# A change to a kernel

A Trainium2 kernel in raw Bass. Each change is traced through the code before it is run; then its result is given, and at the end why.

## The inputs

From the reference program:

~~~python
kernel_name = 'mk_macaron_d1_jaxref_r8_d6e7a3'
_drawn_inputs = setup_inputs
def setup_inputs(seed: int=0):
    np.random.seed(seed)
    _w = jnp.asarray
    def _L0_attn_setup():
        import jax, jax.numpy as jnp
        import numpy as np
        C = 128
        H = 16
        K = 2
        B, N = (4, 512)
        def _heads(t):
            shp = t.shape
            d = shp[-1] // H
            t = t.reshape(shp[:-1] + (H, d))
            return jnp.swapaxes(t, -2, -3)
        key = jax.random.key(seed)
        ks_ = jax.random.split(key, 12)
        s = 1.0 / np.sqrt(C)
        inp = {'x': jax.random.normal(ks_[0], (B, N, C), dtype=jnp.float32), 'Wq': jax.random.normal(ks_[1], (C, C), dtype=jnp.float32) * s, 'bq': jnp.zeros((C,), dtype=jnp.float32), 'Wk': jax.random.normal(ks_[2], (K, C, C), dtype=jnp.float32) * s, 'bk': jnp.zeros((K, C), dtype=jnp.float32), 'Wv': jax.random.normal(ks_[3], (K, C, C), dtype=jnp.float32) * s, 'bv': jnp.zeros((K, C), dtype=jnp.float32), 'Wo': jax.random.normal(ks_[4], (C, C), dtype=jnp.float32) * s, 'bo': jnp.zeros((C,), dtype=jnp.float32), 'ln_g': jnp.ones((C,), dtype=jnp.float32), 'ln_b': jnp.zeros((C,), dtype=jnp.float32)}
        return inp
    _L0_attn_in = _L0_attn_setup()
    def _L0_ffn_setup():
        import jax, jax.numpy as jnp
        import numpy as np
        B, T, DIM = (2, 256, 128)
        H, DH, E, K = (16, 64, 8, 2)
        key = jax.random.key(seed)
        ks = jax.random.split(key, 7)
        s = 0.02
        return {'x': jax.random.normal(ks[0], (B, T, DIM), jnp.float32), 'Wq': jax.random.normal(ks[1], (H, DH, DIM), jnp.float32) * s, 'Wk': jax.random.normal(ks[2], (H, DH, DIM), jnp.float32) * s, 'Wv': jax.random.normal(ks[3], (E, DH, DIM), jnp.float32) * s, 'Ws': jax.random.normal(ks[4], (H, E, DIM), jnp.float32) * s, 'Wd': jax.random.normal(ks[5], (H, E, DIM), jnp.float32) * s, 'Wo': jax.random.normal(ks[6], (E, DIM, DH), jnp.float32) * s}
    _L0_ffn_in = _L0_ffn_setup()
    _d = {'L0_attn_x': _L0_attn_in['x'], 'L0_attn_Wq': _L0_attn_in['Wq'], 'L0_attn_bq': _L0_attn_in['bq'], 'L0_attn_Wk': _L0_attn_in['Wk'], 'L0_attn_bk': _L0_attn_in['bk'], 'L0_attn_Wv': _L0_attn_in['Wv'], 'L0_attn_bv': _L0_attn_in['bv'], 'L0_attn_Wo': _L0_attn_in['Wo'], 'L0_attn_bo': _L0_attn_in['bo'], 'L0_attn_ln_g': _L0_attn_in['ln_g'], 'L0_attn_ln_b': _L0_attn_in['ln_b'], 'L0_ffn_Wq': _L0_ffn_in['Wq'], 'L0_ffn_Wk': _L0_ffn_in['Wk'], 'L0_ffn_Wv': _L0_ffn_in['Wv'], 'L0_ffn_Ws': _L0_ffn_in['Ws'], 'L0_ffn_Wd': _L0_ffn_in['Wd'], 'L0_ffn_Wo': _L0_ffn_in['Wo']}
    _x0 = _d['L0_attn_x']
    _d['L0_attn_x'] = jax.random.normal(jax.random.fold_in(jax.random.key(seed), 1), (32, 256, 128), dtype=_x0.dtype)
    del _x0
    return _d
def setup_inputs(seed=0):
    import zlib
    import numpy as np
    out = dict(_drawn_inputs(seed))
    spreads = {'L0_attn_bq': (0.0, 0.1),
     'L0_attn_bk': (0.0, 0.614),
     'L0_attn_bv': (0.0, 0.597),
     'L0_attn_bo': (0.0, 0.1),
     'L0_attn_ln_g': (1.0, 0.2),
     'L0_attn_ln_b': (0.0, 0.1)}
    factors = {'L0_ffn_Wq': 8.0,
     'L0_ffn_Wk': 8.0,
     'L0_ffn_Wv': 4.11,
     'L0_ffn_Ws': 5.856,
     'L0_ffn_Wd': 6.32,
     'L0_ffn_Wo': 4.148}
    for name, (base, spread) in spreads.items():
        noise = np.random.default_rng([zlib.crc32(name.encode()), seed]).standard_normal(out[name].shape)
        drawn = base * np.exp(spread * noise) if base else spread * noise
        out[name] = jnp.asarray(drawn.astype(out[name].dtype))
    for name, factor in factors.items():
        out[name] = (out[name] * factor).astype(out[name].dtype)
    return out
~~~

## The kernel

This version passes the check below. Parts that the changes do not touch are left out, as marked.

~~~python
from contextlib import ExitStack
import concourse.bass as bass
from concourse import mybir
F32 = mybir.dt.float32
F32R = mybir.dt.float32r
BF16 = mybir.dt.bfloat16
ALU = mybir.AluOpType
ACT = mybir.ActivationFunctionType
AX_X = mybir.AxisListType.X
P = 128
EPS = 1e-5
BANKS = 4
XRING = 10
LOWEST = -3.0e38
LEAD = 7
PICKS = 13
SHARES = 4
MASKS = 4
def macaron_kernel(nc, x, WqT, WkT, WvT, WgT, WoT, aWq, aWkv, aWo, b_q, b_kv, b_k, b_o, ln_g, ln_b,
                   ident_d, diagv_d, diago_d, ramp_d, heads_d, out):
    NSEQ, T, C = x.shape
    NT = T // P
    E, DH = WoT.shape[1], WoT.shape[0]
    H = WqT.shape[1] // DH
    QSCALE = float(DH) ** -0.5
    SSCALE = (1.0 / 512.0) ** 2
    assert C == P and 2 * DH == P and T == 2 * P and H == 16 and E == 8 and NSEQ >= LEAD
    ctx = ExitStack()
    with ctx:
        def sb(name, shape, dtype=F32):
            return ctx.enter_context(nc.sbuf_tensor(name, shape, dtype))
        def semaphore(name):
            return ctx.enter_context(nc.semaphore(name))
        def dram(name, shape):
            return nc.dram_tensor(name, shape, F32, kind="Internal").ap()
# ... lines 36 to 41 left out
        wq = sb("wq", [P, 2, H * DH], F32R)
        wk = sb("wk", [P, 2, H * DH], F32R)
        wv = sb("wv", [P, 2, E * DH], F32R)
        wg = sb("wg", [P, 2, H * 2 * E], F32R)
# ... lines 46 to 55 left out
        power = sb("power", [P, NT])
        X = sb("X", [P, XRING, NT, C])
        XN = sb("XN", [P, NT, C])
        XT = sb("XT", [P, 3, 2, T], F32R)
        STAT = sb("STAT", [P, 3, NT, 6])
        MV = sb("MV", [P, 3, NT, 2])
        RSTD = sb("RSTD", [P, 3, NT])
        QK = sb("QK", [P, 2, 2, T])
        NMAX = sb("NMAX", [P, 2, 2, NT])
        PB = sb("PB", [P, 2, 2, NT, T])
        PT = sb("PT", [P, 4, NT, T])
        SUM = sb("SUM", [P, 2, NT, H])
        V = sb("V", [P, 2, H, NT, DH])
        GS = sb("GS", [P, 2 * H * NT, E])
        GM = sb("GM", [P, 2 * H * NT, E])
        EQ = sb("EQ", [P, 2 * H * NT, E], BF16)
        FW = sb("FW", [P, 2 * H * NT, E], BF16)
        F1 = sb("F1", [P, 2 * H * NT, E], BF16)
        F2 = sb("F2", [P, 2 * H * NT, E], BF16)
        MAXV = sb("MAXV", [P, 2, 2 * H * NT])
        MAXR = sb("MAXR", [P, 2 * H * NT], BF16)
        SG = sb("SG", [P, 2, H * NT])
        T1 = sb("T1", [P, H * NT, E])
        T2 = sb("T2", [P, H * NT, E])
        MIX = sb("MIX", [P, E, NT, H])
        MASK = sb("MASK", [P, MASKS, H * NT, E], BF16)
        RSUM = sb("RSUM", [P, H * NT])
        MASKR = sb("MASKR", [P, H, NT, E])
        PJ = sb("PJ", [P, E, NT, DH])
        PR = sb("PR", [P, 8, NT * DH])
        MT = sb("MT", [P, 8, NT * H])
        BT = sb("BT", [P, 16, 8, H])
        VM = sb("VM", [P, 2, 4, 2, NT * DH])
        AO = sb("AO", [P, 2, 4 * NT * DH])
        AR = sb("AR", [P, 16, NT * DH])
        MASKT = sb("MASKT", [P, 16, NT * E])
        MB = sb("MB", [P, 32, E, 8])
        OT = sb("OT", [P, E, P])
        AXN = sb("AXN", [P, NT, C + 1])
        AXT = sb("AXT", [P, T])
        GRAM = sb("GRAM", [P, C + 1])
        GK = sb("GK", [P, 2 * C])
        KSUM = sb("KSUM", [P, 2])
        SV = sb("SV", [P, 2, C])
        S0 = sb("S0", [P, C])
        ST = sb("ST", [P, C])
        AQ = sb("AQ", [P, T])
        AA = sb("AA", [P, NT, C])
        AAN = sb("AAN", [P, NT, C])
        AAT = sb("AAT", [P, T])
# ... lines 106 to 110 left out
        psS = ctx.enter_context(nc.psum_tensor("psS", [P, 2, 2, NT, T], F32))
        psT = ctx.enter_context(nc.psum_tensor("psT", [P, BANKS, 512], F32))
# ... lines 113 to 121 left out
        NPASS = len(order)
        total = 4 * NPASS
        QUARTERS = range(-12, total + 6)
        nth = {}
# ... lines 126 to 128 left out
        attn_pass = {a: p for p, a in nth.items()}
        def runs(p):
            return 0 <= p < NPASS
        def attends(p):
            return runs(p) and order[p][1]
        def works(n):
            return 0 <= n < total
        def items_of(n):
# ... lines 137 to 145 left out
                items.append(("product", n - 1))
            if r == 2 and runs(p - 1):
                items += [("expand", p - 1, b) for b in range(2)]
            if works(n + 1):
                items += [("qk", 2 * n + 2), ("qk", 2 * n + 3)]
            if r == 0:
                if runs(p + 2):
# ... lines 153 to 159 left out
                    items.append(("expert", p + 2, 1))
                if attends(p - 3):
                    items.append(("attn_out", p - 3))
            if r == 2:
                if runs(p + 3):
                    items.append(("xturn", p + 3))
                if attends(p - 2):
                    items += [("attn_x", p - 2), ("attn_gram", p - 2)]
            if r == 3:
                if runs(p + 3):
                    items.append(("gates", p + 3))
# ... lines 171 to 181 left out
        s_const = semaphore("s_const")
        s_late = semaphore("s_late")
        s_x = [semaphore(f"s_x{i}") for i in range(XRING)]
        s_out = [semaphore(f"s_out{i}") for i in range(XRING)]
        s_full = [semaphore(f"s_full{i}") for i in range(BANKS)]
        s_free = [semaphore(f"s_free{i}") for i in range(BANKS)]
        s_value = [semaphore(f"s_value{i}") for i in range(2)]
        s_vw = [semaphore(f"s_vw{i}") for i in range(2)]
        s_aow = [semaphore(f"s_aow{i}") for i in range(2)]
        s_bt = [semaphore(f"s_bt{i}") for i in range(2)]
        s_mb = [semaphore(f"s_mb{i}") for i in range(2)]
        (s_whi, s_split, s_resid, s_power, s_score, s_max, s_exp, s_stat, s_rstd, s_xn, s_xhi,
         s_pick, s_share, s_sig, s_mixw, s_mt, s_pjw, s_pr, s_rsum, s_maskr, s_maskw, s_maskt, s_ar,
         s_astat, s_arstd, s_axn, s_bstat, s_brstd, s_bxn, s_st0, s_ksum, s_one, s_xa) = (semaphore(name) for name in (
             "s_whi", "s_split", "s_resid", "s_power", "s_score", "s_max", "s_exp", "s_stat", "s_rstd", "s_xn", "s_xhi",
             "s_pick", "s_share", "s_sig", "s_mixw", "s_mt", "s_pjw", "s_pr", "s_rsum", "s_maskr", "s_maskw", "s_maskt", "s_ar",
             "s_astat", "s_arstd", "s_axn", "s_bstat", "s_brstd", "s_bxn", "s_st0", "s_ksum", "s_one", "s_xa"))
        def bank(*item):
            return psT[:, place[item] % BANKS, :]
        def wait_full(eng, *item):
            if item in place:
                eng.wait_ge(s_full[place[item] % BANKS], place[item] // BANKS + 1)
        def wait_freed(eng, *item):
            if item in place:
                eng.wait_ge(s_free[place[item] % BANKS], place[item] // BANKS + 1)
        def wait_vacant(eng, *item):
            if place[item] >= BANKS:
                eng.wait_ge(s_free[place[item] % BANKS], place[item] // BANKS)
        def full(*item):
            return s_full[place[item] % BANKS]
        def freed(*item):
            return s_free[place[item] % BANKS]
        def wait_x(eng, p):
            s, first = order[p]
            if first:
                eng.wait_ge(s_x[s % XRING], 16 * (s // XRING + 1))
            else:
                eng.wait_ge(s_xa, s + 1)
        def x_of(p):
            return X[:, order[p][0] % XRING]
        def x_rows(t, s):
            return t[s].rearrange("(p n) c -> p (n c)", n=NT)
# ... lines 224 to 238 left out
            def store_values(q, half):
                for a in range(2):
                    wait_freed(eng, "values", q, half, a)
                eng.dma_start(Vd[q % 2].rearrange("(k q x) -> q k x", q=P, x=NT * DH)[:, 8 * half:8 * half + 8, :],
                              VM[:, half].rearrange("p g a x -> p (g a) x")).then_inc(s_vw[half], 16)
            def load_values(q, half):
                rows = slice(64 * half, 64 * half + 64)
                eng.wait_ge(s_split, 4)
                eng.wait_ge(s_vw[half], 16 * (q + 1))
                wait_full(eng, "product", 4 * (q - 2) + 3)
                eng.dma_start(V[rows, q % 2].rearrange("p h n d -> p (h n d)"),
                              Vd[q % 2].rearrange("(p x) -> p x", p=P)[rows]).then_inc(s_value[q % 2], 16)
# ... lines 251 to 326 left out
        def tensor_program(eng):
            def scores(n, ab):
                wait_freed(eng, "qk", 2 * n + ab)
                if n >= 1:
                    eng.wait_ge(s_exp, 8 * (n - 1) + 4 * ab + 4)
                for it in range(NT):
                    for j in range(2):
                        own = slice(64 * j, 64 * j + 64)
                        last = eng.matmul(psS[:, ab, j, it, :], QK[own, ab, 0, it * P:(it + 1) * P], QK[own, ab, 1, :], start=True, stop=True)
                last.then_inc(s_score)
            def values(q, half):
                wait_vacant(eng, "values", q, half, 0)
                wait_vacant(eng, "values", q, half, 1)
                eng.wait_ge(s_bt[half], q + 1)
                eng.wait_ge(s_pr, 16 * (q + 1))
                for k in range(8):
                    for u in range(2):
                        for a in range(2):
                            rows = slice(64 * a, 64 * a + 64)
                            last = eng.matmul(bank("values", q, half, a)[64 * u:64 * u + 64, k * DH:(k + 1) * DH],
                                              BT[rows, 8 * half + k, 4 * u:4 * u + 4].rearrange("p t h -> p (t h)"),
                                              PR[rows, 4 * half + k // NT, k % NT * DH:(k % NT + 1) * DH], start=True, stop=True)
                            if k == 7 and u == 1:
                                last.then_inc(full("values", q, half, a))
# ... lines 351 to 361 left out
            def product(m):
# ... lines 363 to 366 left out
                M = bank("product", m)
# ... lines 368 to 376 left out
            def expand(q, b):
                wait_vacant(eng, "expand", q, b)
                if b == 0:
                    eng.wait_ge(s_ar, 16 * (q + 1))
                eng.wait_ge(s_mb[b], q + 1)
                for k in range(8):
                    for i in range(NT):
                        dst = bank("expand", q, b)[64 * i:64 * i + 64].rearrange("p (e k) -> p e k", e=E)
                        last = eng.matmul(dst[:, :, 8 * k:8 * k + 8], AR[:, 8 * b + k, i * DH:(i + 1) * DH], MB[:, 2 * (8 * b + k) + i, :, :],
                                          start=True, stop=True)
                last.then_inc(full("expand", q, b))
            def split_mm(dst, left, right):
                eng.matmul(dst, left(0), right(0), start=True, stop=False)
                eng.matmul(dst, left(0), right(1), start=False, stop=False)
                return eng.matmul(dst, left(1), right(0), start=False, stop=True)
            def project(m):
                q, i = divmod(m, 8)
                wait_vacant(eng, "qk", m)
                if i == 0:
                    eng.wait_ge(s_split, 4)
                    wait_freed(eng, "xturn", q)
                M = bank("qk", m)
                split_mm(M[:, 0:T], lambda c: wq[:, c, i * P:(i + 1) * P], lambda c: XT[:, q % 3, c, :])
                split_mm(M[:, T:2 * T], lambda c: wk[:, c, i * P:(i + 1) * P], lambda c: XT[:, q % 3, c, :]).then_inc(full("qk", m))
            def turn(n, t):
                ab, j = divmod(t, 2)
                wait_vacant(eng, "turn", n, t)
                eng.wait_ge(s_exp, 8 * n + 2 * t + 2)
                M = bank("turn", n, t)
                for it in range(NT):
                    for jt in range(NT):
                        last = eng.transpose(M[:, jt * T + it * P:jt * T + (it + 1) * P], PB[:, ab, j, it, jt * P:(jt + 1) * P], ident[:, :])
                last.then_inc(full("turn", n, t))
            def turn_rows(dst, source):
                eng.transpose(dst[:, 0:P], source[:, 0, :], ident[:, :])
                return eng.transpose(dst[:, P:2 * P], source[:, 1, :], ident[:, :])
            for n in QUARTERS:
# ... lines 414 to 425 left out
                if r == 2 and runs(p - 1):
                    expand(p - 1, 0)
                    expand(p - 1, 1)
                if works(n + 1):
                    project(2 * n + 2)
                    project(2 * n + 3)
                if r in (0, 1) and runs(p + 2):
                    q = p + 2
                    wait_vacant(eng, "expert", q, r)
                    split_mm(bank("expert", q, r), lambda c: XT[:, q % 3, c, r * P:(r + 1) * P], lambda c: wv[:, c, :]).then_inc(full("expert", q, r))
                if r == 0 and attends(p - 3):
                    q = p - 3
                    M = bank("attn_state", q)
                    wait_vacant(eng, "attn_state", q)
                    wait_freed(eng, "attn_keys", q)
                    for k in range(2):
                        last = eng.matmul(M[:, k * C:(k + 1) * C], GK[:, k * C:(k + 1) * C], awkv[:, (2 + k) * C:(3 + k) * C], start=True, stop=True)
                    last.then_inc(full("attn_state", q))
                    wait_vacant(eng, "attn_q", q)
                    wait_freed(eng, "attn_x", q)
                    eng.matmul(bank("attn_q", q)[:, 0:T], awq[:, :], AXT[:, :]).then_inc(full("attn_q", q))
                if r == 0 and attends(p - 4):
                    q = p - 4
                    M = bank("attn_w", q)
                    wait_vacant(eng, "attn_w", q)
                    wait_freed(eng, "attn_turn", q)
                    eng.matmul(M[:, 0:C], AAT[:, 0:P], awo[:, :])
                    eng.matmul(M[:, C:2 * C], AAT[:, P:2 * P], awo[:, :]).then_inc(full("attn_w", q))
                if r == 1 and attends(p - 3):
                    q = p - 3
                    M = bank("attn_out", q)
                    wait_vacant(eng, "attn_out", q)
                    wait_freed(eng, "attn_q", q)
                    eng.wait_ge(s_st0, 3 * nth[q] + 3)
                    eng.matmul(M[:, 0:C], AQ[:, 0:P], ST[:, :])
                    eng.matmul(M[:, C:2 * C], AQ[:, P:2 * P], ST[:, :]).then_inc(full("attn_out", q))
                if r == 2 and runs(p + 3):
                    q = p + 3
                    wait_vacant(eng, "xturn", q)
                    eng.wait_ge(s_const, 80)
                    eng.wait_ge(s_xn, 2 * q + 2)
                    turn_rows(bank("xturn", q), XN).then_inc(full("xturn", q))
                if r == 2 and attends(p - 2):
                    q = p - 2
                    wait_vacant(eng, "attn_x", q)
                    eng.wait_ge(s_axn, 2 * nth[q] + 2)
                    turn_rows(bank("attn_x", q), AXN[:, :, 0:C]).then_inc(full("attn_x", q))
                    wait_vacant(eng, "attn_gram", q)
                    eng.wait_ge(s_one, 1)
                    for t in range(NT):
                        last = eng.matmul(bank("attn_gram", q)[:, 0:C + 1], AXN[:, t, 0:C], AXN[:, t, :], start=t == 0, stop=t == NT - 1)
                    last.then_inc(full("attn_gram", q))
                if r == 3 and runs(p + 3):
                    q = p + 3
                    M = bank("gates", q)
                    wait_vacant(eng, "gates", q)
                    eng.wait_ge(s_split, 4)
                    wait_freed(eng, "xturn", q)
                    for it in range(NT):
                        last = split_mm(M[:, it * T:(it + 1) * T], lambda c: XT[:, q % 3, c, it * P:(it + 1) * P], lambda c: wg[:, c, :])
                    last.then_inc(full("gates", q))
                if r == 3 and attends(p - 3):
                    q = p - 3
                    wait_vacant(eng, "attn_turn", q)
                    eng.wait_ge(s_bxn, 2 * nth[q] + 2)
                    turn_rows(bank("attn_turn", q), AAN).then_inc(full("attn_turn", q))
                if r == 3 and attends(p - 2):
                    q = p - 2
                    M = bank("attn_keys", q)
                    eng.wait_ge(s_resid, 5)
                    wait_vacant(eng, "attn_keys", q)
                    wait_freed(eng, "attn_gram", q)
                    eng.matmul(M[:, 0:2 * C], GRAM[:, 0:C], awkv[:, 0:2 * C], start=True, stop=True)
# ... lines 499 to 505 left out
        def vector_program(eng):
            rows = 2 * H * NT
            shape = [P, rows, E]
            def largest(k, values):
                eng.tensor_reduce(MAXV[:, k, :], values, AX_X, ALU.max).then_inc(s_pick)
            def equal(k, values, at):
                eng.wait_ge(s_pick, at)
                eng.tensor_tensor(EQ[:, :, :], values, MAXV[:, k, :].unsqueeze(2).to_broadcast(shape), ALU.is_equal).then_inc(s_pick)
            def weigh(at):
                eng.wait_ge(s_pick, at)
                eng.tensor_tensor(FW[:, :, :], EQ[:, :, :], rampb[:, :].unsqueeze(1).to_broadcast(shape), ALU.mult).then_inc(s_pick)
            def highest(at):
                eng.wait_ge(s_pick, at)
                eng.tensor_reduce(MAXR[:, :], FW[:, :, :], AX_X, ALU.max).then_inc(s_pick)
            def first(chosen, at):
                eng.wait_ge(s_pick, at)
                eng.tensor_tensor(chosen, FW[:, :, :], MAXR[:, :].unsqueeze(2).to_broadcast(shape), ALU.is_equal).then_inc(s_pick)
            def statistics(s, base, k, source):
                for t in range(NT):
                    eng.bn_stats(STAT[:, k, t, :], source[:, t, :]).then_inc(s)
                for t in range(NT):
                    eng.wait_ge(s, base + t + 1)
                    eng.bn_aggr(MV[:, k, t, :], STAT[:, k, t, :]).then_inc(s)
# ... lines 529 to 538 left out
            for n in QUARTERS:
# ... lines 540 to 555 left out
                        eng.scalar_tensor_tensor(xs, bank("output", p - 2, it)[:, 0:C], 0.5, xs, ALU.mult, ALU.add).then_inc(freed("output", p - 2, it))
# ... lines 557 to 575 left out
                if works(n - 1):
                    m = n - 1
                    wait_full(eng, "product", m)
                    if m >= 2:
                        eng.wait_ge(s_aow[m % 2], 16 * (m // 2))
                    eng.tensor_copy(AO[:, m % 2, :], bank("product", m)).then_inc(freed("product", m))
                if r == 0 and runs(q):
                    wait_freed(eng, "gates", q)
                    largest(0, GS[:, :, :])
                    equal(0, GS[:, :, :], at + 1)
                if r == 1 and attends(p - 2):
                    wait_freed(eng, "output", p - 2, 0)
                    wait_freed(eng, "output", p - 2, 1)
                    statistics(s_astat, 4 * nth[p - 2], 1, x_of(p - 2))
                if r == 1 and runs(q):
                    eng.wait_ge(s_pick, at + 5)
                    eng.scalar_tensor_tensor(GM[:, :, :], F1[:, :, :], LOWEST, GS[:, :, :], ALU.mult, ALU.add).then_inc(s_pick)
                if r == 2 and runs(q):
                    equal(1, GM[:, :, :], at + 7)
                if r == 3 and runs(q):
                    eng.wait_ge(s_pick, at + 12)
                    eng.reciprocal(SG[:, :, :], SG[:, :, :]).then_inc(s_pick)
                if r == 0 and attends(p - 3):
                    M = bank("attn_state", p - 3)
                    wait_full(eng, "attn_state", p - 3)
                    a = nth[p - 3]
                    for k in range(2):
                        eng.wait_ge(s_ksum, a + 1)
                        step = eng.scalar_tensor_tensor(SV[:, k, :], bkv[:, (2 + k) * C:(3 + k) * C], KSUM[:, k:k + 1], M[:, k * C:(k + 1) * C], ALU.mult, ALU.add)
                        step.then_inc(s_st0 if k == 0 else freed("attn_state", p - 3))
                    eng.wait_ge(s_st0, 3 * a + 1)
                    eng.scalar_tensor_tensor(S0[:, :], SV[:, 0, :], SSCALE, headmask[:, :], ALU.mult, ALU.mult).then_inc(s_st0)
                    eng.wait_ge(s_st0, 3 * a + 2)
                    wait_freed(eng, "attn_state", p - 3)
                    eng.tensor_tensor(ST[:, :], SV[:, 1, :], S0[:, :], ALU.mult).then_inc(s_st0)
                if r == 0 and attends(p - 4):
                    xs = x_of(p - 4).rearrange("p n c -> p (n c)")
                    wait_full(eng, "attn_w", p - 4)
                    eng.tensor_tensor(xs, bank("attn_w", p - 4)[:, 0:NT * C], xs, ALU.add).then_inc(freed("attn_w", p - 4))
                if r == 2 and runs(p + 3):
                    dst = XT[:, (p + 3) % 3]
                    eng.wait_ge(s_xhi, p + 4)
                    eng.tensor_tensor(dst[:, 1, :], bank("xturn", p + 3)[:, 0:T], dst[:, 0, :].bitcast(F32), ALU.subtract).then_inc(freed("xturn", p + 3))
                if r == 0 and runs(q):
                    weigh(at + 2)
                if r == 2 and runs(q):
                    weigh(at + 8)
                if r == 3 and attends(p - 2):
                    M = bank("attn_keys", p - 2)
                    wait_full(eng, "attn_keys", p - 2)
                    if nth[p - 2] > 0:
                        wait_full(eng, "attn_state", attn_pass[nth[p - 2] - 1])
                    eng.scalar_tensor_tensor(KSUM[:, :], bk[:, :], float(T), M[:, 2 * C:2 * C + 2], ALU.mult, ALU.add).then_inc(s_ksum)
                    wait_freed(eng, "attn_gram", p - 2)
                    eng.scalar_tensor_tensor(GK[:, :], bkv[:, 0:2 * C], GRAM[:, C:C + 1], M[:, 0:2 * C], ALU.mult, ALU.add).then_inc(freed("attn_keys", p - 2))
                if works(n):
                    for t in (1, 3):
                        wait_full(eng, "turn", n, t)
                        wait_full(eng, "product", n - 1)
                        eng.tensor_copy(PT[:, t].rearrange("p n t -> p (n t)"), bank("turn", n, t)).then_inc(freed("turn", n, t))
        @block.scalar
        def scalar_program(eng):
            eng.dma_start(ident[:], ident_d).then_inc(s_const, 16)
            eng.dma_start(raw_k, WkT).then_inc(s_const, 16)
            eng.dma_start(raw_v, WvT).then_inc(s_const, 16)
            eng.wait_ge(s_const, 80)
            for weights, w in ((raw_g, wg), (raw_q, wq), (raw_k, wk), (raw_v, wv)):
                eng.activation(w[:, 0, :], weights, ACT.Copy, scale=QSCALE if w is wq else 1.0).then_inc(s_whi)
            def exponentials(n, ab):
                p, r = divmod(n, 4)
                eng.wait_ge(s_max, 2 * n + ab + 1)
                wait_full(eng, "turn", n - 1, 2 * ab + 1)
                if r == 0 and ab == 0 and p >= 2:
                    eng.wait_ge(s_maskr, p - 1)
                for j in range(2):
                    for it in range(NT):
                        head = 4 * r + 2 * ab + j
                        eng.activation(PB[:, ab, j, it, :], psS[:, ab, j, it, :], ACT.Exp, bias=NMAX[:, ab, j, it:it + 1],
                                       accum_out=SUM[:, p % 2, it, head:head + 1]).then_inc(s_exp)
            def copy_values(q, half):
                if q >= 1:
                    eng.wait_ge(s_vw[half], 16 * q)
                for a in range(2):
                    wait_full(eng, "values", q, half, a)
                    eng.activation(VM[:, half, :, a, :], bank("values", q, half, a).rearrange("p (g x) -> p g x", g=4), ACT.Copy).then_inc(freed("values", q, half, a))
            for n in QUARTERS:
                p, r = divmod(n, 4)
# ... lines 663 to 671 left out
                    copy_values(p + 1, 0)
                if r == 3 and runs(p + 1):
                    copy_values(p + 1, 1)
                if works(n):
                    exponentials(n, 1)
                if r == 2 and runs(p - 1):
                    for b in range(2):
                        wait_full(eng, "expand", p - 1, b)
                        wait_full(eng, "output", p - 2, 0)
                        wait_full(eng, "output", p - 2, 1)
                        eng.activation(OT[:, :, 64 * b:64 * b + 64], bank("expand", p - 1, b).rearrange("p (e k) -> p e k", e=E), ACT.Copy).then_inc(freed("expand", p - 1, b))
                if works(n + 1):
                    for ab in range(2):
                        m = 2 * n + 2 + ab
                        wait_full(eng, "qk", m)
                        if n >= 0:
                            eng.wait_ge(s_score, 2 * n + ab + 1)
                        eng.activation(QK[:, ab, :, :].rearrange("p k t -> p (k t)"), bank("qk", m), ACT.Copy).then_inc(freed("qk", m))
                if r in (0, 1) and runs(p + 2):
                    q = p + 2
                    wait_full(eng, "expert", q, r)
                    if q >= 1:
                        eng.wait_ge(s_pjw, 16 * q)
                    eng.activation(PJ[:, :, r, :], bank("expert", q, r).rearrange("p (e d) -> p e d", e=E), ACT.Copy).then_inc(freed("expert", q, r))
                if r == 0 and attends(p - 3):
                    q = p - 3
                    wait_full(eng, "attn_q", q)
                    if nth[q] > 0:
                        wait_full(eng, "attn_out", attn_pass[nth[q] - 1])
                    eng.activation(AQ[:, :], bank("attn_q", q)[:, 0:T], ACT.Identity, bias=bq[:, 0:1]).then_inc(freed("attn_q", q))
                if r == 1 and attends(p - 3):
                    q = p - 3
                    wait_full(eng, "attn_out", q)
                    if nth[q] > 0:
                        eng.wait_ge(s_bxn, 2 * nth[q])
                    eng.activation(AA[:, :, :].rearrange("p n c -> p (n c)"), bank("attn_out", q)[:, 0:NT * C], ACT.Copy).then_inc(freed("attn_out", q))
                if r == 2 and runs(p + 3):
                    q = p + 3
                    wait_full(eng, "xturn", q)
                    if q >= 3:
                        wait_full(eng, "qk", 8 * (q - 3) + 7)
                        wait_full(eng, "expert", q - 3, 1)
                    eng.activation(XT[:, q % 3, 0, :], bank("xturn", q)[:, 0:T], ACT.Copy).then_inc(s_xhi)
                if r == 2 and attends(p - 2):
                    q = p - 2
                    wait_full(eng, "attn_x", q)
                    if nth[q] > 0:
                        wait_full(eng, "attn_q", attn_pass[nth[q] - 1])
                    eng.activation(AXT[:, :], bank("attn_x", q)[:, 0:T], ACT.Copy).then_inc(freed("attn_x", q))
                    wait_full(eng, "attn_gram", q)
                    if nth[q] > 0:
                        wait_full(eng, "attn_keys", attn_pass[nth[q] - 1])
                        wait_freed(eng, "attn_keys", attn_pass[nth[q] - 1])
                    eng.activation(GRAM[:, :], bank("attn_gram", q)[:, 0:C + 1], ACT.Copy).then_inc(freed("attn_gram", q))
                if r == 3 and runs(p + 3):
                    q = p + 3
                    wait_full(eng, "gates", q)
                    if q >= 1:
                        eng.wait_ge(s_pick, PICKS * (q - 1) + 6)
                    eng.activation(GS[:, :, :].rearrange("p r e -> p (r e)"), bank("gates", q), ACT.Copy).then_inc(freed("gates", q))
                if r == 3 and attends(p - 3):
                    q = p - 3
                    wait_full(eng, "attn_turn", q)
                    if nth[q] > 0:
                        wait_full(eng, "attn_w", attn_pass[nth[q] - 1])
                    eng.activation(AAT[:, :], bank("attn_turn", q)[:, 0:T], ACT.Identity, bias=lnb[:, 0:1], scale=lng[:, 0:1]).then_inc(freed("attn_turn", q))
                if works(n):
                    for t in (0, 2):
                        wait_full(eng, "turn", n, t)
                        wait_full(eng, "product", n - 1)
                        eng.activation(PT[:, t].rearrange("p n t -> p (n t)"), bank("turn", n, t), ACT.Copy).then_inc(freed("turn", n, t))
        @block.gpsimd
        def pool_program(eng):
            def normalise(s_from, base, s_mid, s_done, k, dst, source):
                eng.wait_ge(s_from, base + 4)
                eng.tensor_scalar(RSTD[:, k, :], MV[:, k, :, 1], EPS, None, ALU.add).then_inc(s_mid)
                eng.wait_ge(s_mid, base // 2 + 1)
                eng.tensor_tensor(RSTD[:, k, :], RSTD[:, k, :], power[:, :], ALU.pow).then_inc(s_mid)
                eng.wait_ge(s_mid, base // 2 + 2)
                for t in range(NT):
                    eng.tensor_scalar(dst[:, t, 0:C], source[:, t, :], MV[:, k, t, 0:1], RSTD[:, k, t:t + 1],
                                      ALU.subtract, ALU.mult).then_inc(s_done)
            def spread_mix(q, half):
                eng.wait_ge(s_mt, 16 * (q + 1))
                for a in range(2):
                    wait_full(eng, "values", q - 1, half, a)
                eng.tensor_tensor(BT[:, 8 * half:8 * half + 8], MT[:, 4 * half:4 * half + 4, :].rearrange("p g (n h) -> p (g n) h", n=NT).unsqueeze(2).to_broadcast([P, 8, 8, H]),
                                  diagv[:, :, :].unsqueeze(1).to_broadcast([P, 8, 8, H]), ALU.mult).then_inc(s_bt[half])
            def spread_mask(q, b):
                eng.wait_ge(s_maskt, 16 * (q + 1))
                wait_full(eng, "expand", q - 1, b)
                eng.tensor_tensor(MB[:, 16 * b:16 * b + 16].rearrange("p k e t -> p (k e) t"),
                                  MASKT[:, 8 * b:8 * b + 8, :].rearrange("p g x -> p (g x)").unsqueeze(2).to_broadcast([P, 16 * E, 8]),
                                  diago[:, :].unsqueeze(1).to_broadcast([P, 16 * E, 8]), ALU.mult).then_inc(s_mb[b])
            def of(t, kind):
                return t[:, :, :].rearrange("p (r k) e -> p k r e", k=2)[:, kind]
# ... lines 768 to 781 left out
            def scaled_mask(q):
                eng.wait_ge(s_rsum, q + 1)
                eng.wait_ge(s_share, SHARES * q + 1)
                if q >= 1:
                    eng.wait_ge(s_maskw, 16 * q)
                eng.tensor_tensor(MASKR[:, :, :, :].rearrange("p h n e -> p n h e"),
                                  MASK[:, q % MASKS].rearrange("p (n h) e -> p n h e", n=NT),
                                  RSUM[:, :].rearrange("p (n h) -> p n h", n=NT).unsqueeze(3).to_broadcast([P, NT, H, E]),
                                  ALU.mult).then_inc(s_maskr)
# ... lines 791 to 824 left out
def kernel(**inputs):
# ... lines 826 to 833 left out
    head = 8
# ... lines 835 to 860 left out
    args = [nc.dram_tensor(f"in_{k}", v.shape, mybir.dt.from_np(v.dtype), kind="ExternalInput").ap()
            for k, v in arrays.items()]
    out = nc.dram_tensor("out", x.shape, F32, kind="ExternalOutput").ap()
# ... lines 864 to 867 left out
~~~

## The check

Each version is built for the chip and then run in the instruction-level simulator with its race detector on. The run must end, and the outputs must be finite and agree with the reference within bounds. A version can fail by a data race, a semaphore race, a deadlock, NaN or inf, wrong values, a read of memory that it has not written, or a refusal by the build. The simulator fills memory that was never written with NaN and refuses most reads of bytes that still belong to an earlier tile.

## Change 1, to the kernel above

~~~diff
--- before.py
+++ after.py
@@ -60,7 +60,7 @@
         STAT = sb("STAT", [P, 3, NT, 6])
         MV = sb("MV", [P, 3, NT, 2])
         RSTD = sb("RSTD", [P, 3, NT])
-        QK = sb("QK", [P, 2, 2, T])
+        QK = sb("QK", [P, 2, 2, 2, T], F32R)
         NMAX = sb("NMAX", [P, 2, 2, NT])
         PB = sb("PB", [P, 2, 2, NT, T])
         PT = sb("PT", [P, 4, NT, T])
@@ -146,6 +146,11 @@
                 items.append(("product", n - 1))
             if r == 2 and runs(p - 1):
                 items += [("expand", p - 1, b) for b in range(2)]
+            if r == 2:
+                if runs(p + 3):
+                    items.append(("xturn", p + 3))
+                if attends(p - 2):
+                    items += [("attn_x", p - 2), ("attn_gram", p - 2)]
             if works(n + 1):
                 items += [("qk", 2 * n + 2), ("qk", 2 * n + 3)]
             if r == 0:
@@ -160,11 +165,6 @@
                     items.append(("expert", p + 2, 1))
                 if attends(p - 3):
                     items.append(("attn_out", p - 3))
-            if r == 2:
-                if runs(p + 3):
-                    items.append(("xturn", p + 3))
-                if attends(p - 2):
-                    items += [("attn_x", p - 2), ("attn_gram", p - 2)]
             if r == 3:
                 if runs(p + 3):
                     items.append(("gates", p + 3))
@@ -192,10 +192,10 @@
         s_mb = [semaphore(f"s_mb{i}") for i in range(2)]
         (s_whi, s_split, s_resid, s_power, s_score, s_max, s_exp, s_stat, s_rstd, s_xn, s_xhi,
          s_pick, s_share, s_sig, s_mixw, s_mt, s_pjw, s_pr, s_rsum, s_maskr, s_maskw, s_maskt, s_ar,
-         s_astat, s_arstd, s_axn, s_bstat, s_brstd, s_bxn, s_st0, s_ksum, s_one, s_xa) = (semaphore(name) for name in (
+         s_astat, s_arstd, s_axn, s_bstat, s_brstd, s_bxn, s_qhi, s_st0, s_ksum, s_one, s_xa) = (semaphore(name) for name in (
              "s_whi", "s_split", "s_resid", "s_power", "s_score", "s_max", "s_exp", "s_stat", "s_rstd", "s_xn", "s_xhi",
              "s_pick", "s_share", "s_sig", "s_mixw", "s_mt", "s_pjw", "s_pr", "s_rsum", "s_maskr", "s_maskw", "s_maskt", "s_ar",
-             "s_astat", "s_arstd", "s_axn", "s_bstat", "s_brstd", "s_bxn", "s_st0", "s_ksum", "s_one", "s_xa"))
+             "s_astat", "s_arstd", "s_axn", "s_bstat", "s_brstd", "s_bxn", "s_qhi", "s_st0", "s_ksum", "s_one", "s_xa"))
         def bank(*item):
             return psT[:, place[item] % BANKS, :]
         def wait_full(eng, *item):
@@ -330,9 +330,11 @@
                 if n >= 1:
                     eng.wait_ge(s_exp, 8 * (n - 1) + 4 * ab + 4)
                 for it in range(NT):
-                    for j in range(2):
-                        own = slice(64 * j, 64 * j + 64)
-                        last = eng.matmul(psS[:, ab, j, it, :], QK[own, ab, 0, it * P:(it + 1) * P], QK[own, ab, 1, :], start=True, stop=True)
+                    for term, (cq, ck) in enumerate(((0, 0), (0, 1), (1, 0))):
+                        for j in range(2):
+                            own = slice(64 * j, 64 * j + 64)
+                            last = eng.matmul(psS[:, ab, j, it, :], QK[own, cq, ab, 0, it * P:(it + 1) * P], QK[own, ck, ab, 1, :],
+                                              start=term == 0, stop=term == 2)
                 last.then_inc(s_score)
             def values(q, half):
                 wait_vacant(eng, "values", q, half, 0)
@@ -426,6 +428,22 @@
                 if r == 2 and runs(p - 1):
                     expand(p - 1, 0)
                     expand(p - 1, 1)
+                if r == 2 and runs(p + 3):
+                    q = p + 3
+                    wait_vacant(eng, "xturn", q)
+                    eng.wait_ge(s_const, 80)
+                    eng.wait_ge(s_xn, 2 * q + 2)
+                    turn_rows(bank("xturn", q), XN).then_inc(full("xturn", q))
+                if r == 2 and attends(p - 2):
+                    q = p - 2
+                    wait_vacant(eng, "attn_x", q)
+                    eng.wait_ge(s_axn, 2 * nth[q] + 2)
+                    turn_rows(bank("attn_x", q), AXN[:, :, 0:C]).then_inc(full("attn_x", q))
+                    wait_vacant(eng, "attn_gram", q)
+                    eng.wait_ge(s_one, 1)
+                    for t in range(NT):
+                        last = eng.matmul(bank("attn_gram", q)[:, 0:C + 1], AXN[:, t, 0:C], AXN[:, t, :], start=t == 0, stop=t == NT - 1)
+                    last.then_inc(full("attn_gram", q))
                 if works(n + 1):
                     project(2 * n + 2)
                     project(2 * n + 3)
@@ -459,22 +477,6 @@
                     eng.wait_ge(s_st0, 3 * nth[q] + 3)
                     eng.matmul(M[:, 0:C], AQ[:, 0:P], ST[:, :])
                     eng.matmul(M[:, C:2 * C], AQ[:, P:2 * P], ST[:, :]).then_inc(full("attn_out", q))
-                if r == 2 and runs(p + 3):
-                    q = p + 3
-                    wait_vacant(eng, "xturn", q)
-                    eng.wait_ge(s_const, 80)
-                    eng.wait_ge(s_xn, 2 * q + 2)
-                    turn_rows(bank("xturn", q), XN).then_inc(full("xturn", q))
-                if r == 2 and attends(p - 2):
-                    q = p - 2
-                    wait_vacant(eng, "attn_x", q)
-                    eng.wait_ge(s_axn, 2 * nth[q] + 2)
-                    turn_rows(bank("attn_x", q), AXN[:, :, 0:C]).then_inc(full("attn_x", q))
-                    wait_vacant(eng, "attn_gram", q)
-                    eng.wait_ge(s_one, 1)
-                    for t in range(NT):
-                        last = eng.matmul(bank("attn_gram", q)[:, 0:C + 1], AXN[:, t, 0:C], AXN[:, t, :], start=t == 0, stop=t == NT - 1)
-                    last.then_inc(full("attn_gram", q))
                 if r == 3 and runs(p + 3):
                     q = p + 3
                     M = bank("gates", q)
@@ -582,16 +584,32 @@
                 if r == 0 and runs(q):
                     wait_freed(eng, "gates", q)
                     largest(0, GS[:, :, :])
-                    equal(0, GS[:, :, :], at + 1)
                 if r == 1 and attends(p - 2):
                     wait_freed(eng, "output", p - 2, 0)
                     wait_freed(eng, "output", p - 2, 1)
                     statistics(s_astat, 4 * nth[p - 2], 1, x_of(p - 2))
+                if r == 2 and runs(p - 1):
+                    for b in range(2):
+                        wait_full(eng, "expand", p - 1, b)
+                        wait_full(eng, "output", p - 2, 0)
+                        wait_full(eng, "output", p - 2, 1)
+                        eng.tensor_copy(OT[:, :, 64 * b:64 * b + 64], bank("expand", p - 1, b).rearrange("p (e k) -> p e k", e=E)).then_inc(freed("expand", p - 1, b))
+                if r == 2 and runs(p + 3):
+                    dst = XT[:, (p + 3) % 3]
+                    eng.wait_ge(s_xhi, p + 4)
+                    eng.tensor_tensor(dst[:, 1, :], bank("xturn", p + 3)[:, 0:T], dst[:, 0, :].bitcast(F32), ALU.subtract).then_inc(freed("xturn", p + 3))
+                if r == 2 and runs(q):
+                    equal(1, GM[:, :, :], at + 7)
+                if works(n + 1):
+                    for ab in range(2):
+                        m = 2 * n + 2 + ab
+                        eng.wait_ge(s_qhi, m + 1)
+                        eng.tensor_tensor(QK[:, 1, ab], bank("qk", m).rearrange("p (k t) -> p k t", k=2), QK[:, 0, ab].bitcast(F32), ALU.subtract).then_inc(freed("qk", m))
+                if r == 0 and runs(q):
+                    equal(0, GS[:, :, :], at + 1)
                 if r == 1 and runs(q):
                     eng.wait_ge(s_pick, at + 5)
                     eng.scalar_tensor_tensor(GM[:, :, :], F1[:, :, :], LOWEST, GS[:, :, :], ALU.mult, ALU.add).then_inc(s_pick)
-                if r == 2 and runs(q):
-                    equal(1, GM[:, :, :], at + 7)
                 if r == 3 and runs(q):
                     eng.wait_ge(s_pick, at + 12)
                     eng.reciprocal(SG[:, :, :], SG[:, :, :]).then_inc(s_pick)
@@ -612,10 +630,6 @@
                     xs = x_of(p - 4).rearrange("p n c -> p (n c)")
                     wait_full(eng, "attn_w", p - 4)
                     eng.tensor_tensor(xs, bank("attn_w", p - 4)[:, 0:NT * C], xs, ALU.add).then_inc(freed("attn_w", p - 4))
-                if r == 2 and runs(p + 3):
-                    dst = XT[:, (p + 3) % 3]
-                    eng.wait_ge(s_xhi, p + 4)
-                    eng.tensor_tensor(dst[:, 1, :], bank("xturn", p + 3)[:, 0:T], dst[:, 0, :].bitcast(F32), ALU.subtract).then_inc(freed("xturn", p + 3))
                 if r == 0 and runs(q):
                     weigh(at + 2)
                 if r == 2 and runs(q):
@@ -629,7 +643,7 @@
                     wait_freed(eng, "attn_gram", p - 2)
                     eng.scalar_tensor_tensor(GK[:, :], bkv[:, 0:2 * C], GRAM[:, C:C + 1], M[:, 0:2 * C], ALU.mult, ALU.add).then_inc(freed("attn_keys", p - 2))
                 if works(n):
-                    for t in (1, 3):
+                    for t in (3,):
                         wait_full(eng, "turn", n, t)
                         wait_full(eng, "product", n - 1)
                         eng.tensor_copy(PT[:, t].rearrange("p n t -> p (n t)"), bank("turn", n, t)).then_inc(freed("turn", n, t))
@@ -641,17 +655,24 @@
             eng.wait_ge(s_const, 80)
             for weights, w in ((raw_g, wg), (raw_q, wq), (raw_k, wk), (raw_v, wv)):
                 eng.activation(w[:, 0, :], weights, ACT.Copy, scale=QSCALE if w is wq else 1.0).then_inc(s_whi)
-            def exponentials(n, ab):
+            def exponentials(n, ab, heads=(0, 1)):
                 p, r = divmod(n, 4)
                 eng.wait_ge(s_max, 2 * n + ab + 1)
-                wait_full(eng, "turn", n - 1, 2 * ab + 1)
-                if r == 0 and ab == 0 and p >= 2:
-                    eng.wait_ge(s_maskr, p - 1)
-                for j in range(2):
+                for j in heads:
+                    t = 2 * ab + j
+                    wait_full(eng, "turn", n - 1, t)
+                    if r == 0 and t == 0 and p >= 2:
+                        eng.wait_ge(s_rsum, p - 1)
                     for it in range(NT):
-                        head = 4 * r + 2 * ab + j
                         eng.activation(PB[:, ab, j, it, :], psS[:, ab, j, it, :], ACT.Exp, bias=NMAX[:, ab, j, it:it + 1],
-                                       accum_out=SUM[:, p % 2, it, head:head + 1]).then_inc(s_exp)
+                                       accum_out=SUM[:, p % 2, it, 4 * r + t:4 * r + t + 1]).then_inc(s_exp)
+            def rounded(n):
+                for ab in range(2):
+                    m = 2 * n + 2 + ab
+                    wait_full(eng, "qk", m)
+                    if n >= 0:
+                        eng.wait_ge(s_score, 2 * n + ab + 1)
+                    eng.activation(QK[:, 0, ab, :, :], bank("qk", m).rearrange("p (k t) -> p k t", k=2), ACT.Copy).then_inc(s_qhi)
             def copy_values(q, half):
                 if q >= 1:
                     eng.wait_ge(s_vw[half], 16 * q)
@@ -672,21 +693,36 @@
                     copy_values(p + 1, 0)
                 if r == 3 and runs(p + 1):
                     copy_values(p + 1, 1)
-                if works(n):
-                    exponentials(n, 1)
-                if r == 2 and runs(p - 1):
-                    for b in range(2):
-                        wait_full(eng, "expand", p - 1, b)
-                        wait_full(eng, "output", p - 2, 0)
-                        wait_full(eng, "output", p - 2, 1)
-                        eng.activation(OT[:, :, 64 * b:64 * b + 64], bank("expand", p - 1, b).rearrange("p (e k) -> p e k", e=E), ACT.Copy).then_inc(freed("expand", p - 1, b))
-                if works(n + 1):
-                    for ab in range(2):
-                        m = 2 * n + 2 + ab
-                        wait_full(eng, "qk", m)
-                        if n >= 0:
-                            eng.wait_ge(s_score, 2 * n + ab + 1)
-                        eng.activation(QK[:, ab, :, :].rearrange("p k t -> p (k t)"), bank("qk", m), ACT.Copy).then_inc(freed("qk", m))
+                if r in (0, 3):
+                    if works(n):
+                        exponentials(n, 1, (0,))
+                    if works(n + 1):
+                        rounded(n)
+                    if works(n):
+                        exponentials(n, 1, (1,))
+                else:
+                    if works(n):
+                        exponentials(n, 1)
+                if r == 2 and runs(p + 3):
+                    q = p + 3
+                    wait_full(eng, "xturn", q)
+                    if q >= 3:
+                        wait_full(eng, "qk", 8 * (q - 3) + 7)
+                        wait_full(eng, "expert", q - 3, 1)
+                    eng.activation(XT[:, q % 3, 0, :], bank("xturn", q)[:, 0:T], ACT.Copy).then_inc(s_xhi)
+                if r == 2 and attends(p - 2):
+                    q = p - 2
+                    wait_full(eng, "attn_x", q)
+                    if nth[q] > 0:
+                        wait_full(eng, "attn_q", attn_pass[nth[q] - 1])
+                    eng.activation(AXT[:, :], bank("attn_x", q)[:, 0:T], ACT.Copy).then_inc(freed("attn_x", q))
+                    wait_full(eng, "attn_gram", q)
+                    if nth[q] > 0:
+                        wait_full(eng, "attn_keys", attn_pass[nth[q] - 1])
+                        wait_freed(eng, "attn_keys", attn_pass[nth[q] - 1])
+                    eng.activation(GRAM[:, :], bank("attn_gram", q)[:, 0:C + 1], ACT.Copy).then_inc(freed("attn_gram", q))
+                if r in (1, 2) and works(n + 1):
+                    rounded(n)
                 if r in (0, 1) and runs(p + 2):
                     q = p + 2
                     wait_full(eng, "expert", q, r)
@@ -705,24 +741,6 @@
                     if nth[q] > 0:
                         eng.wait_ge(s_bxn, 2 * nth[q])
                     eng.activation(AA[:, :, :].rearrange("p n c -> p (n c)"), bank("attn_out", q)[:, 0:NT * C], ACT.Copy).then_inc(freed("attn_out", q))
-                if r == 2 and runs(p + 3):
-                    q = p + 3
-                    wait_full(eng, "xturn", q)
-                    if q >= 3:
-                        wait_full(eng, "qk", 8 * (q - 3) + 7)
-                        wait_full(eng, "expert", q - 3, 1)
-                    eng.activation(XT[:, q % 3, 0, :], bank("xturn", q)[:, 0:T], ACT.Copy).then_inc(s_xhi)
-                if r == 2 and attends(p - 2):
-                    q = p - 2
-                    wait_full(eng, "attn_x", q)
-                    if nth[q] > 0:
-                        wait_full(eng, "attn_q", attn_pass[nth[q] - 1])
-                    eng.activation(AXT[:, :], bank("attn_x", q)[:, 0:T], ACT.Copy).then_inc(freed("attn_x", q))
-                    wait_full(eng, "attn_gram", q)
-                    if nth[q] > 0:
-                        wait_full(eng, "attn_keys", attn_pass[nth[q] - 1])
-                        wait_freed(eng, "attn_keys", attn_pass[nth[q] - 1])
-                    eng.activation(GRAM[:, :], bank("attn_gram", q)[:, 0:C + 1], ACT.Copy).then_inc(freed("attn_gram", q))
                 if r == 3 and runs(p + 3):
                     q = p + 3
                     wait_full(eng, "gates", q)
@@ -736,7 +754,7 @@
                         wait_full(eng, "attn_w", attn_pass[nth[q] - 1])
                     eng.activation(AAT[:, :], bank("attn_turn", q)[:, 0:T], ACT.Identity, bias=lnb[:, 0:1], scale=lng[:, 0:1]).then_inc(freed("attn_turn", q))
                 if works(n):
-                    for t in (0, 2):
+                    for t in (0, 1, 2):
                         wait_full(eng, "turn", n, t)
                         wait_full(eng, "product", n - 1)
                         eng.activation(PT[:, t].rearrange("p n t -> p (n t)"), bank("turn", n, t), ACT.Copy).then_inc(freed("turn", n, t))
~~~

### Trace

1. The diff in order.
 - `QK` grows from `[P,2,2,T]` F32 to `[P,2,2,2,T]` F32R, 4 KiB to 8 KiB per partition.
 - `items_of`: at r == 2 the items `xturn`, `attn_x`, `attn_gram` move ahead of the two `qk` items. This changes `place`, hence banks of `psT`.
 - New semaphore `s_qhi`, at the same position in both tuples.
 - `scores`: three matmuls per (it, j) into `psS`.
 - Tensor: the `xturn`, `attn_x`, `attn_gram` blocks move ahead of `project`.
 - Vector: takes over the `OT` copy; the `xturn` low part moves up; new low part of `QK`, freeing `qk`; `equal(0)` moves down and `equal(1)` moves within its quarter; only `PT` slot 3 is copied here.
 - Scalar: `exponentials` takes `heads`, waits per t and on `s_rsum`; `rounded(n)` writes the high part of `QK` and increments `s_qhi`; its position depends on r; the `OT` copy leaves; `xturn`/`attn_x`/`attn_gram` move ahead of `rounded` at r == 2; `PT` slots 0, 1, 2 are copied here.

2. Space. The growth is 4 KiB. The printed tensors add to roughly 160 KB per partition, against about 208 KiB usable; a few small tensors are in left-out lines. This is not near the limit as far as it can be formed.

3. `scores` and the accumulate bits. `psS[:, ab, j]` is NT*T*4 = 2048 bytes, one bank. For it = 0 the order is term 0 (j 0, j 1), term 1 (j 0, j 1), term 2 (j 0, j 1). Does a start clear an open group? The two open groups differ in j, so they lie in different banks. The it = 1 start reuses bank (ab, j) only after it = 0 reached `stop=term == 2`; clearing removes bits, not data. The two row tiles also keep separate banks. Nothing is lost here.

4. `QK` ordering. `rounded(n)` waits full qk m and `s_score >= 2n+ab+1`, writes `QK[:, 0, ab]`, increments `s_qhi`. For n = -1, m = 0, 1 give counts 1, 2; for n = 10, m = 22, 23 give 23, 24. Vector waits `s_qhi >= m+1`, reads `bank("qk", m)` and the high part, writes the low part, increments `freed("qk", m)`. The tensor engine waits on that in `scores`. The old low part was read by scores(n, ab), whose completion the scalar engine saw before incrementing `s_qhi`. The order holds through the chain, and both PSUM reads of the bank are separated by `s_qhi`. `start`/`stop` shapes are [64,128] and [64,256]; the vector instruction has one PSUM input and one SBUF input, which is legal.

5. The moved `xturn` block at r == 2: which waits went with it? On the scalar engine, with q = p+3:
 `wait_full(eng, "qk", 8 * (q - 3) + 7)`, i.e. qk 8p+7. This guards XT slot q % 3 = p % 3, which pass p still reads.
 At n = 4p+2, `project(2 * n + 3)` is project(8p+7). So the awaited item is the second projection of this same quarter. Before, that projection stood ahead of the turn in both `items_of` and the tensor program. Now it stands behind it.
 Does the tensor engine reach project(8p+7) while the scalar engine waits? That depends on bank vacancy.

6. Places at r == 2, with k the place of `xturn`. If `attends(p - 2)`:
 - expand b 0 at k-2, b 1 at k-1
 - xturn at k, attn_x at k+1, attn_gram at k+2
 - qk 2n+2 at k+3, qk 2n+3 at k+4.
 The numbering itself sits in left-out lines; `place[item] % BANKS`, `place[item] // BANKS` and the `items` appends fix it as consecutive positions in list order, as the vacancy counts require. With BANKS = 4, qk 2n+3 takes the bank of xturn. `wait_vacant` before project(2n+3) therefore needs the `freed` increment of xturn(p+3).

7. Who makes that increment? Only the vector line ending `.then_inc(freed("xturn", p + 3))`, after `eng.wait_ge(s_xhi, p + 4)`. Who raises `s_xhi` to p+4? Only the scalar activation into `XT[:, q % 3, 0, :]` for q = p+3, placed after the wait of step 5. The loop is:
 - tensor: project(8p+7) waits for xturn(p+3) freed;
 - vector: that free waits for `s_xhi >= p+4`;
 - scalar: that increment waits for qk 8p+7 full, which is project(8p+7).
 This closes a cycle, with no timing in it.

8. First trips by hand. p = 0, n = 2: q = 3, the wait is on qk 7. `attends(-2)` is false, so xturn k, qk 6 k+1, qk 7 k+2; qk 7 needs place k-2, not xturn. No cycle. p = 1, n = 6: `attends(-1)` is false; qk 15 needs k-2, which is expand(0, 0), freed by the vector copy standing ahead of the xturn subtraction. Its waits are on fulls of expand and on output(-1), absent from `place`. This passes too.
 p = 2, n = 10: `attends(0)` asks for `order[0][1]`. A non-first pass waits `s_xa >= s+1`, produced by a first pass's attention, so the first entry of `order` is a first pass. `runs(5)` holds, since NSEQ is at least 7 with two passes each. The scalar engine waits qk 23; project(23) needs the bank of xturn(5); xturn(5) is freed after `s_xhi >= 6`; that waits on the scalar engine. It stalls at n = 10.

9. Could something free it? `q >= 3` is true (5). `item in place` holds for qk 23, since `works(11)`. A count on that bank's `s_free` cannot come from a later item, because later items wait in turn. The attn_x and attn_gram copies stand behind the same scalar wait, so they do not help either.

10. Remaining places, briefly. `s_rsum >= p-1` in place of `s_maskr`: its producer is in left-out lines. `exponentials` split: `s_exp` counts keep the order t = 2, t = 3. `PT` slot 1 still waits full product(n-1), and a reader is told through `freed("turn", n, 1)`. `equal(0)`, at+1, still precedes `weigh(at + 2)`; `equal(1)`, at+7, precedes `weigh(at + 8)`. `OT` on vector keeps the three full waits. The XT low part still follows `s_xhi`. The Trainium skill's "PSUM — Partial Sum Buffer" rule on a start clearing the whole bank was met in step 3. For 64-row F32R operands the Trainium skill does not say of any restriction.

11. Weighing. The cycle of steps 5 to 8 is certain on every schedule, because it is made of waits alone, and is met in the third pass, before any output of the whole run can be compared. No earlier race, bad read or illegal operand was found in the printed lines. The forecast is a hang at quarter n = 10, with the tensor engine at project(23), vector at `s_xhi >= 6` and scalar at full qk 23. The doubt left is in the unseen numbering of `place` and in the left-out lines.

Verdict before the run: it deadlocks (chance of passing: 4 in 100).

### Result

The version deadlocked.

~~~text
DeadlockException: Deadlock detected!
simulate(): machine quiescent with 22 timeline(s) still parked — deadlock:
  core 0 I-219: parked on SemWait { wait: SyncWait { sync_type: semaphore, id: 123, ant_name: Some("s_full1"), wait_mode: sem_ge_imm, wait_value: Some(31), wait_reg: None }, receive_overhead_ns: 0 }
  core 0 I-41334: parked on SemWait { wait: SyncWait { sync_type: semaphore, id: 150, ant_name: Some("s_xhi"), wait_mode: sem_ge_imm, wait_value: Some(6), wait_reg: None }, receive_overhead_ns: 7 }
  core 0 I-49266: parked on SemWait { wait: SyncWait { sync_type: semaphore, id: 122, ant_name: Some("s_full0"), wait_mode: sem_ge_imm, wait_value: Some(30), wait_reg: None }, receive_overhead_ns: 4 }
  core 0 I-5150: parked on SemWait { wait: SyncWait { sync_type: semaphore, id: 126, ant_name: Some("s_free0"), wait_mode: sem_ge_imm, wait_value: Some(29), wait_reg: None }, receive_overhead_ns: 29 }
[cut]
~~~

## Trying a fix

Steps 5 to 8 found it. `s_xhi` at 6 is vector awaiting `xturn` 5, `s_free0` at 29 tensor's `project(23)`, `s_full0` at 30 scalar awaiting `qk` 23; the message is cut. The early turn needs an `XT` slot that pass p no longer reads: a fourth.

~~~diff
--- before.py
+++ after.py
@@ -57,5 +57,5 @@
         X = sb("X", [P, XRING, NT, C])
         XN = sb("XN", [P, NT, C])
-        XT = sb("XT", [P, 3, 2, T], F32R)
+        XT = sb("XT", [P, 4, 2, T], F32R)
         STAT = sb("STAT", [P, 3, NT, 6])
         MV = sb("MV", [P, 3, NT, 2])
@@ -399,6 +399,6 @@
                     wait_freed(eng, "xturn", q)
                 M = bank("qk", m)
-                split_mm(M[:, 0:T], lambda c: wq[:, c, i * P:(i + 1) * P], lambda c: XT[:, q % 3, c, :])
-                split_mm(M[:, T:2 * T], lambda c: wk[:, c, i * P:(i + 1) * P], lambda c: XT[:, q % 3, c, :]).then_inc(full("qk", m))
+                split_mm(M[:, 0:T], lambda c: wq[:, c, i * P:(i + 1) * P], lambda c: XT[:, q % 4, c, :])
+                split_mm(M[:, T:2 * T], lambda c: wk[:, c, i * P:(i + 1) * P], lambda c: XT[:, q % 4, c, :]).then_inc(full("qk", m))
             def turn(n, t):
                 ab, j = divmod(t, 2)
@@ -451,5 +451,5 @@
                     q = p + 2
                     wait_vacant(eng, "expert", q, r)
-                    split_mm(bank("expert", q, r), lambda c: XT[:, q % 3, c, r * P:(r + 1) * P], lambda c: wv[:, c, :]).then_inc(full("expert", q, r))
+                    split_mm(bank("expert", q, r), lambda c: XT[:, q % 4, c, r * P:(r + 1) * P], lambda c: wv[:, c, :]).then_inc(full("expert", q, r))
                 if r == 0 and attends(p - 3):
                     q = p - 3
@@ -485,5 +485,5 @@
                     wait_freed(eng, "xturn", q)
                     for it in range(NT):
-                        last = split_mm(M[:, it * T:(it + 1) * T], lambda c: XT[:, q % 3, c, it * P:(it + 1) * P], lambda c: wg[:, c, :])
+                        last = split_mm(M[:, it * T:(it + 1) * T], lambda c: XT[:, q % 4, c, it * P:(it + 1) * P], lambda c: wg[:, c, :])
                     last.then_inc(full("gates", q))
                 if r == 3 and attends(p - 3):
@@ -596,5 +596,5 @@
                         eng.tensor_copy(OT[:, :, 64 * b:64 * b + 64], bank("expand", p - 1, b).rearrange("p (e k) -> p e k", e=E)).then_inc(freed("expand", p - 1, b))
                 if r == 2 and runs(p + 3):
-                    dst = XT[:, (p + 3) % 3]
+                    dst = XT[:, (p + 3) % 4]
                     eng.wait_ge(s_xhi, p + 4)
                     eng.tensor_tensor(dst[:, 1, :], bank("xturn", p + 3)[:, 0:T], dst[:, 0, :].bitcast(F32), ALU.subtract).then_inc(freed("xturn", p + 3))
@@ -707,8 +707,8 @@
                     q = p + 3
                     wait_full(eng, "xturn", q)
-                    if q >= 3:
-                        wait_full(eng, "qk", 8 * (q - 3) + 7)
-                        wait_full(eng, "expert", q - 3, 1)
-                    eng.activation(XT[:, q % 3, 0, :], bank("xturn", q)[:, 0:T], ACT.Copy).then_inc(s_xhi)
+                    if q >= 4:
+                        wait_full(eng, "qk", 8 * (q - 4) + 7)
+                        wait_full(eng, "expert", q - 4, 1)
+                    eng.activation(XT[:, q % 4, 0, :], bank("xturn", q)[:, 0:T], ACT.Copy).then_inc(s_xhi)
                 if r == 2 and attends(p - 2):
                     q = p - 2
~~~

With q = p+3 the scalar wait becomes `qk` 8p-1, projected a whole pass earlier, so `xturn` is freed without `project(8p+7)` and the cycle opens. Every printed reader and writer of `XT` takes the same modulus. The slot costs 2 KiB per partition on roughly 165, under about 208. The risk is a left-out use of `XT`, or a race or value fault past quarter 10 that the hang hid. A pass is expected. Chance of passing: 83 in 100.

The patched version passed the check.

The run confirms that the four-slot `XT` cures the deadlock: the patched version ended with outputs in bounds and no race reported; it was not run on a chip. Tensor, vector and scalar keep the moved `xturn` order, and no part of the change is undone. The price is 2 KiB per partition. The hunks ran only together, so none is proven alone. A use of `XT` in the left-out lines, if there is one, is covered only by the run.

## Why change 1 failed

The rule that decides comes from the code's own waits: an engine may not wait for an item whose bank comes free only through that engine's own later increment. Before the change, `project(2 * n + 3)` stood ahead of the turn, so the awaited item never needed the turn's bank. The Trainium skill's "Debugging Trainium Hangs" lists unsatisfiable semaphore waits as a cause, so a chip would hang too (not run).

The trace in hindsight. The forecast was right, with the right cause. Steps 5 to 8 decided it: the same-quarter wait on qk 8p+7, the distance of four places, and the first `attends(p - 2)` at n = 10. Step 6 assumed consecutive numbering of `place`, and step 8 inferred from unseen lines that the first entry of `order` is a first pass; the message agrees with both. Step 8's "No cycle" for p = 0 left unnamed the item at k-2, which lies in left-out lines; the run getting as far as the third pass settles it. Step 10 left the `s_rsum` producer open; the patched version keeps that wait and passes.

To carry over. When a producer block moves ahead of another in a shared bank ring, list the waits that must be met before the bank is freed, on every engine in that chain. Check that none needs an item now issued later on the same queue when that item, or one issued between the two, needs the bank being held.
